# A change to a kernel

A Trainium2 kernel in raw Bass. Each change is traced through the code before it is run; then its result is given, and at the end why.

## The inputs

From the reference program:

~~~python
kernel_name = 'mk_lm_tower_d1_tok_ids1024_r4_0212c5'
~~~

The reference program's inputs, by name, type and shape:

~~~text
x: int32 [64, 128]
L0_tok_level_emb: float32 [32, 256]
L0_attn_Wq: float32 [256, 256]
L0_attn_Wkv: float32 [512, 256]
L0_attn_Wproj: float32 [256, 256]
L0_attn_bproj: float32 [256]
L0_ffn_gate_w: float32 [8, 256]
L0_ffn_gate_b: float32 [8]
L0_ffn_expert_w: float32 [8, 256, 256]
L0_ffn_expert_b: float32 [8, 256]
~~~

## The kernel

This version passes the check below. Parts that the changes do not touch are left out, as marked.

~~~python
from contextlib import ExitStack
import concourse.bass as bass
from concourse import mybir
F32, BF16 = mybir.dt.float32, mybir.dt.bfloat16
I8, I16, I32 = mybir.dt.int8, mybir.dt.int16, mybir.dt.int32
ALU = mybir.AluOpType
ACT = mybir.ActivationFunctionType
AX = mybir.AxisListType
B, N, C = 64, 128, 256
L, H, D = 32, 16, 16
E, K = 8, 2
SCALE_EMB, EPS = 0.15, 1e-5
OPEN, CLOSE = (40, 91, 123), (41, 93, 125)
QF = 16.0
KC = C // 128
H4 = H // 4
YT = E // 2
GB = 8
NG = B // GB
GS = 32
NT = NG * GS // 128
QG = NG // NT
S = NG * GS
NPASS = GB * L // GS
SLOTS = NT * YT
ROUNDS = GB // 2
FAR = 4096.0
def layer_kernel(nc, x, emb, wqT, wkT, wvT, wpT, bproj, gwT, gb, ew, eb, out, lev_dram):
    ctx = ExitStack()
    with ctx:
        def sb(name, shape, dt=F32):
            return ctx.enter_context(nc.sbuf_tensor(name, shape, dt))
        def sem(name):
            return ctx.enter_context(nc.semaphore(name))
        part_i = sb("part_i", [128, 1], I32)
        part_bits = sb("part_bits", [128, 5], I32)
# ... lines 37 to 46 stand in the diff
        ident = sb("ident", [128, 128], BF16)
# ... lines 48 to 60 stand in the diff
        w_f = {n: sb(f"w{n}_f", [128, KC, C]) for n in "kqvp"}
        w_8 = {n: sb(f"w{n}_8", [128, KC, C], I8) for n in "kqvp"}
        w_b = {n: sb(f"w{n}_b", [128, KC, C], BF16) for n in "kqvp"}
# ... lines 64 to 68 left out
        delta = sb("delta", [B, N])
        scan_in = sb("scan_in", [B, N, 2])
        scan_out = sb("scan_out", [B, N, 2])
        lev = sb("lev", [B, N], BF16)
        sid = sb("sid", [B, N], BF16)
# ... lines 74 to 79 stand in the diff
        deep = sb("deep", [1, 1], I32)
        levT = sb("levT", [128, B], BF16)
        onehot = sb("onehot", [128, 4, L, 16], BF16)
# ... lines 83 to 89 stand in the diff
        cnt2 = sb("cnt2", [128, NT, L], BF16)
        levB = sb("levB", [128, NT, GB * N], BF16)
        pick = sb("pick", [128, NT, GB, N])
# ... lines 93 to 95 left out
        xq = sb("xq", [L, C], BF16)
        xqT4 = sb("xqT4", [128, KC, 4, L], BF16)
        q8 = sb("q8", [128, KC, L], I8)
        k8 = sb("k8", [128, KC, L], I8)
# ... lines 100 to 108 stand in the diff
        ext = sb("ext", [128, NT, H, L])
        den = sb("den", [128, NT, H])
        rden = sb("rden", [128, NT, H])
        p16 = sb("p16", [128, NT, H, L], I16)
        pc = sb("pc", [128, NT, H, L], BF16)
        pcT = sb("pcT", [128, NT, H4, 128], BF16)
        z8 = sb("z8", [128, NT, KC, 128], I8)
        zq = sb("zq", [128, NT, KC, 128], BF16)
        st2 = sb("st2", [128, NT, 6])
# ... lines 118 to 124 stand in the diff
        lgm = sb("lgm", [128, NT, E])
        gt = sb("gt", [128, NT, E, E], BF16)
# ... lines 127 to 141 left out
        ps = ctx.enter_context(nc.psum_tensor("ps", [128, 8, 512], F32))
        bank = [ps[:, i, :] for i in range(8)]
# ... lines 144 to 146 left out
        ps_v = bank[5][:, 256:512]
        ps_levT = bank[3][:, 0:B // 2].bitcast(BF16)
        ps_cnt = bank[4][:, 0:16]
        ps_off = bank[5][0:B, 0:128]
        ps_end = bank[5][0:B, 128:129]
        ps_deep = bank[7][0:1, 128:129]
        ps_cntB = bank[6][0:B, 0:L]
        ps_s = bank[7][:, 0:128].rearrange("p (h l) -> p h l", h=4)
        ps_l = bank[5][:, 0:S]
        ps_cnt2 = bank[6][:, 0:NT * L].rearrange("p (t l) -> p t l", t=NT)
        ps_ex = ps[:, 0:4, 0:S]
        ps_pT = [bank[4 + half][:, 0:128].bitcast(BF16).rearrange("p (i s) -> p i s", i=2) for half in range(2)]
        ps_z = [bank[6 + t][:, 0:KC * 128].rearrange("p (k s) -> p k s", k=KC) for t in range(NT)]
        ps_h = [bank[t][:, 0:C] for t in range(NT)]
        ps_xT = [[bank[b][:, 0:128] for b in banks] for banks in ((2, 3), (3, 5))]
# ... lines 162 to 164 left out
        Y_BANK = (6, 2, 7, 6, 7, 1, 6, 7)
# ... lines 166 to 168 left out
        gw_in, gb_in, eb_in = sem("gw_in"), sem("gb_in"), sem("eb_in")
        ew_in = [sem(f"ew_in{n}") for n in range(YT)]
        lev_out, stored = sem("lev_out"), sem("stored")
        levB_in = [sem(f"levB_in{t}") for t in range(NT)]
# ... lines 173 to 179 stand in the diff
        hb_ready, selF_ready = sem("hb_ready"), sem("selF_ready")
        ve1_ready, xq_ready, xqT_ready = sem("ve1_ready"), sem("xq_ready"), sem("xqT_ready")
        lev_ready, used_ready, flag_ready, sid_ready = (
# ... lines 183 to 196 stand in the diff
        kept_ready, gsum_ready, grec_ready = sem("kept_ready"), sem("gsum_ready"), sem("grec_ready")
        w8_ready = {n: sem(f"w{n}8_ready") for n in "kqvp"}
        wb_ready = {n: sem(f"w{n}b_ready") for n in "kqvp"}
        kb_ready, s8_ready, s16_ready, pcT_ready = sem("kb_ready"), sem("s8_ready"), sem("s16_ready"), sem("pcT_ready")
# ... lines 201 to 206 stand in the diff
        xqT_ps, k_ps, q_ps, v_ps = sem("xqT_ps"), sem("k_ps"), sem("q_ps"), sem("v_ps")
        levT_ps, off_ps, deep_ps, cnt_ps, cntB_ps = (
            sem("levT_ps"), sem("off_ps"), sem("deep_ps"), sem("cnt_ps"), sem("cntB_ps"))
        s_ps, l_ps, cnt2_ps, ex_ps, pT_ps, z_ps = (
            sem("s_ps"), sem("l_ps"), sem("cnt2_ps"), sem("ex_ps"), sem("pT_ps"), sem("z_ps"))
        h_ps, xT_ps, lg_ps, gT_ps, bias_ps, y_ps, o_ps = (
# ... lines 213 to 220 left out
        WARM = 2, 2
# ... lines 222 to 271 left out
        def _(pool):
            p = nc.gpsimd
# ... lines 274 to 285 stand in the diff
                                channel_multiplier=-1).then_inc(below_half, 1)
            for i, m in enumerate((below, upto)):
# ... lines 288 to 306 stand in the diff
                for t in range(NT):
                    pool.wait_ge(ve2_ready, NT * blk + t + 1)
                    p.tensor_tensor(rs2[:, t:t + 1], ve2[:, t:t + 1], mhalf[:, :], ALU.pow).then_inc(rs2_ready, 1)
# ... lines 310 to 318 left out
        def _(act):
# ... lines 320 to 325 left out
            def to_bf16(n):
                act.wait_ge(w8_ready[n], 1)
                a.activation(w_b[n][:, :, :], w_8[n][:, :, :], ACT.Copy, scale=1 / QF).then_inc(wb_ready[n], 1)
# ... lines 329 to 335 left out
            a.activation(kb[:, :, :], k8[:, :, :], ACT.Copy, scale=1 / QF).then_inc(kb_ready, 1)
            act.wait_ge(q_ps, 1)
            a.activation(q8[:, :, :], ps_q, ACT.Copy, scale=QF).then_inc(q8_ready, 1)
            act.wait_ge(q8_ready, 1)
            a.activation(qb[:, :, :], q8[:, :, :], ACT.Copy, scale=1 / QF).then_inc(qb_ready, 1)
            to_int8("v")
            act.wait_ge(s_ps, 1)
            a.activation(s8[:, :, :], ps_s, ACT.Copy, scale=D ** -0.5 * QF).then_inc(s8_ready, 1)
            act.wait_ge(s8_ready, 1)
            a.activation(sb16[:, :, :], s8[:, :, :], ACT.Copy).then_inc(s16_ready, 1)
            def one_block(blk):
                first = isinstance(blk, int)
                act.wait_ge(ex_ps, blk + 1)
                for t in range(NT):
                    a.activation(ex[:, t].rearrange("p (i h) l -> p i (h l)", i=H4),
                                 ps_ex[:, :, 128 * t:128 * t + 128], ACT.Exp, scale=1 / QF).then_inc(ex_ready, 1)
                if first:
                    to_bf16("v")
# ... lines 354 to 360 stand in the diff
                        a.activation(pcT[:, t, 2 * half:2 * half + 2], ps_pT[half], ACT.Copy).then_inc(pcT_ready, 1)
                def values(t):
                    act.wait_ge(z_ps, NT * blk + t + 1)
                    a.activation(z8[:, t], ps_z[t], ACT.Copy).then_inc(z8_ready, 1)
                    act.wait_ge(z8_ready, NT * blk + t + 1)
                    a.activation(zq[:, t], z8[:, t], ACT.Copy, scale=1 / QF).then_inc(zq_ready, 1)
                def transposed(t):
                    for k in range(KC):
# ... lines 369 to 375 stand in the diff
                    a.activation(gateT[:, t], ps_gT[t], ACT.Copy).then_inc(gateT_ready, 1)
                def exponentials(t):
                    act.wait_ge(top_ready, NT * blk + t + 1)
                    a.activation(exg[:, t], lgm[:, t], ACT.Exp).then_inc(exg_ready, 1)
                def move(t, r):
                    for i in range(QG):
                        n = QG * (ROUNDS * t + r) + i
                        if by_act(n):
                            act.wait_ge(o_ps, n + 1)
                            b0 = GB * (QG * t + i) + 2 * r
                            a.activation(stage[:, b0:b0 + 2, :].rearrange("p b c -> p (b c)"), x_bank(t, r, i),
                                         ACT.Copy).then_inc(act_staged, 1)
                heads_down(0, range(1))
# ... lines 389 to 408 stand in the diff
            act.wait_ge(deep_ready, 1)
            more = act.value_load(deep[0:1, 0:1], min_val=0, max_val=B)
# ... lines 411 to 416 left out
        def _(dve):
            v = nc.vector
            done = [0]
            def mark(ins):
                done[0] += 1
                ins.then_inc(dve_s, 1)
                return done[0]
            def need(n):
# ... lines 425 to 448 stand in the diff
            need(d2)
            d3 = mark(v.scalar_tensor_tensor(delta[:, :], tok[:, :], float(CLOSE[0]), delta[:, :], ALU.is_equal, ALU.subtract))
            need(s2)
# ... lines 452 to 467 left out
            v.tensor_scalar(used[:, :], lev_max[:, 0:1].broadcast_to([B, 128]), 1.0, None, ALU.add).then_inc(used_ready, 1)
            dve.wait_ge(xqT_ps, 1)
            v.tensor_copy(xqT4[:, :, :, :], ps_xqT.rearrange("p k (a l) -> p k a l", a=1)
# ... lines 471 to 508 stand in the diff
                    dve.wait_ge(next_rows, 4 * blk)
                    owners(blk)
                if first:
# ... lines 512 to 517 left out
                if first:
                    dve.wait_ge(cnt_ps, 1)
                    v.tensor_tensor(cnt[:, :, :], ps_cnt.rearrange("p (a j) -> p a j", a=1).broadcast_to([128, 4, 16]),
                                    mask_v[:, :].rearrange("p (g a) -> p g a", a=1).broadcast_to([128, 4, 16]),
                                    ALU.mult).then_inc(cnt_ready, 1)
                    dve.wait_ge(bp_in, 16)
# ... lines 524 to 529 stand in the diff
                def probabilities(t):
                    n = NT * blk + t + 1
                    c = cnt2[:, t:t + 1, :].broadcast_to([128, H, L])
                    if t == 0:
# ... lines 534 to 561 stand in the diff
                                    .broadcast_to([128, H4, 4, D]), ALU.mult).then_inc(v_ready, 1)
# ... lines 563 to 569 stand in the diff
                    dve.wait_ge(st2_ready, NT * blk + t + 1)
                    if not first:
                        v.memset(tick[0:1, 0:1], 0.0)
# ... lines 573 to 580 stand in the diff
                        dve.wait_ge(levB_in[t], 16 * QG)
                    v.tensor_scalar(pick[:, t].rearrange("p j n -> p (j n)")[:, at], levB[:, t, at], lev_p[:, :], None,
                                    ALU.is_equal).then_inc(pick_ready, 1)
                def gating(t):
# ... lines 585 to 617 left out
                def combine(t, n):
                    s = YT * t + n
                    dve.wait_ge(y_ps, SLOTS * blk + s + 1)
                    for odd in range(2):
                        e = 2 * n + odd
                        at, y, g = acc[:, t, odd, :], bank[Y_BANK[s]][:, odd * C:(odd + 1) * C], gate_x[:, t, e:e + 1]
                        if e == 0:
                            dve.wait_ge(gate_ready, 2 * (NT * blk + t + 1))
                            ins = v.tensor_scalar(at, y, g, None, ALU.mult)
                        elif e == 1:
                            dve.wait_ge(h1_ready, NT * blk + t + 1)
                            ins = v.scalar_tensor_tensor(at, y, g, h1[:, t], ALU.mult, ALU.add)
                        else:
                            dve.wait_ge(y_read, E * (NT * blk + t) + e - 1)
                            if e == E - 2:
                                dve.wait_ge(biased, NT * blk + t + 1)
                            ins = v.scalar_tensor_tensor(at, y, g, at, ALU.mult, ALU.add)
                        ins.then_inc(y_read, 1)
# ... lines 636 to 643 left out
                def move(t, r):
                    for i in range(QG):
                        n = QG * (ROUNDS * t + r) + i
                        if first and by_act(n):
                            continue
                        dve.wait_ge(o_ps, MOVES * blk + n + 1)
                        b0 = GB * (QG * t + i) + 2 * r
                        at = stage[:, b0:b0 + 2, :].rearrange("p b c -> p (b c)")
                        if first:
                            v.tensor_copy(at, x_bank(t, r, i)).then_inc(dve_staged, 1)
                        else:
# ... lines 655 to 661 stand in the diff
                gating(0)
# ... lines 663 to 688 stand in the diff
            dve.wait_ge(deep_ready, 1)
            more = dve.value_load(deep[0:1, 0:1], min_val=0, max_val=B)
# ... lines 691 to 696 left out
        @block.tensor
        def _(pe):
# ... lines 699 to 705 stand in the diff
            pe.wait_ge(xq_ready, 1)
            for k in range(KC):
                ins = nc.tensor.transpose(ps_xqT[:, k, :], xq[:, k * 128:(k + 1) * 128], ident[0:L, 0:L])
# ... lines 709 to 714 left out
            for w, o, done in (("k", ps_k, k_ps), ("q", ps_q, q_ps)):
                pe.wait_ge(wb_ready[w], 1)
                for m in range(KC):
                    for k in range(KC):
                        ins = mm(o[:, m, :], w_b[w][:, k, m * 128:(m + 1) * 128], xqT4[:, k, 0, :],
                                 start=(k == 0), stop=(k == KC - 1))
                ins.then_inc(done, 1)
            def counts(j0, j1):
                for j in range(j0, j1):
# ... lines 724 to 739 stand in the diff
            def one_block(blk):
                first = isinstance(blk, int)
                if not first:
# ... lines 743 to 752 left out
                for i in range(H4):
                    q = slice(32 * i, 32 * i + 32)
                    for t in range(NT):
                        ins = mm(ps_ex[:, i, 128 * t:128 * t + 128], lsel[q, 128 * t:128 * t + 128],
# ... lines 757 to 763 left out
                for t in range(NT):
                    ins = mm(ps_cnt2[:, t, :], rows[:, 128 * t:128 * t + 128], cntB[:, :], start=True, stop=True)
                ins.then_inc(cnt2_ps, 1)
                def embedded(t):
                    mm(ps_h[t], selF[:, 128 * t:128 * t + 128], hb[:, :], start=True, stop=False, skip_group_check=True)
                if first:
                    pe.wait_ge(hb_ready, 1)
                pe.wait_ge(selF_ready, blk + 1)
# ... lines 772 to 789 stand in the diff
                                                  pc[:, t, 4 * i:4 * i + 4, :].rearrange("p h l -> p (h l)"), ident[:, :])
                        if i % 2:
                            ins.then_inc(pT_ps, 1)
# ... lines 793 to 822 stand in the diff
                        pe.wait_ge(gw_in, 16)
                    for k in range(KC):
# ... lines 825 to 830 stand in the diff
                    if first and t == 0:
                        pe.wait_ge(eb_in, 16)
                    pe.wait_ge(gateT_ready, NT * blk + t + 1)
                    mm(ps_bias[t], gateT[:, t], ebs[:, :], start=True, stop=True).then_inc(bias_ps, 1)
                def experts(t, n, ks=range(KC)):
                    s = YT * t + n
                    before = [m for m in range(s) if Y_BANK[m] == Y_BANK[s]]
                    if before and 0 in ks:
                        pe.wait_ge(y_read, E * NT * blk + 2 * (before[-1] + 1))
                    if s == 5 and 0 in ks:
                        pe.wait_ge(h1_ready, NT * (blk + 1))
                    if first and t == 0:
                        pe.wait_ge(ew_in[n], 16)
                    for k in ks:
                        if n == 0:
                            pe.wait_ge(xT_ready, KC * (NT * blk + t) + k + 1)
                        ins = mm(bank[Y_BANK[s]], xT[:, t, k, :], ews[:, n, k, :], start=(k == 0), stop=(k == KC - 1))
                    if KC - 1 in ks:
                        ins.then_inc(y_ps, 1)
                def expand(t, r):
# ... lines 851 to 862 left out
                    for half in range(2):
                        for i in range(QG):
                            q = slice(32 * i, 32 * i + 32)
                            ins = mm(x_bank(t, r, i)[:, half * C:(half + 1) * C], pick[q, t, 2 * r + half, :],
                                     res[q, t, :], start=True, stop=True)
# ... lines 868 to 908 stand in the diff
            more = pe.value_load(deep[0:1, 0:1], min_val=0, max_val=B)
            with pe.If(more > 0):
# ... lines 911 to 944 left out
~~~

## The check

Each version is built for the chip and then run in the instruction-level simulator with its race detector on. The run must end, and the outputs must be finite and agree with the reference within bounds. A version can fail by a data race, a semaphore race, a deadlock, NaN or inf, wrong values, a read of memory that it has not written, or a refusal by the build. The simulator fills memory that was never written with NaN and refuses most reads of bytes that still belong to an earlier tile.

## Change 1, to the kernel above

~~~diff
--- before.py
+++ after.py
@@ -37,10 +37,11 @@
         part_f = sb("part_f", [128, 5])
         lev_s = sb("lev_s", [128, 1])
         lev_p = sb("lev_p", [128, 1])
+        turn = sb("turn", [B, 1])
         last = sb("last", [B, 1])
         col = sb("col", [128, 128])
         scol = sb("scol", [128, NG, GS])
-        gcol = [sb(f"gcol_{i}", [B, NG, GS], BF16) for i in range(3)]
+        gcol = sb("gcol", [B, NG, GS])
         ones = sb("ones", [128, 128], BF16)
         below = [sb(f"below_{i}", [B, B], BF16) for i in range(2)]
         upto = [sb(f"upto_{i}", [B, B], BF16) for i in range(2)]
@@ -48,13 +49,12 @@
         identF = sb("identF", [128, 128])
         lower = sb("lower", [128, E, E], BF16)
         mask_v = sb("mask_v", [128, 4], BF16)
-        mask_k = sb("mask_k", [128, 8], BF16)
+        mask_k = sb("mask_k", [128, 2], BF16)
         rep = sb("rep", [128, L], BF16)
         zeros = sb("zeros", [B, 2 * N])
         mhalf = sb("mhalf", [128, 1])
         lev_table = sb("lev_table", [128, 1, L, 16], BF16)
         tick = sb("tick", [1, 1])
-        warm_up = sb("warm_up", [128, 512], BF16)
         tok = sb("tok", [B, N], I32)
         emb_s = sb("emb_s", [L, C])
         bp = sb("bp", [L, C])
@@ -74,6 +74,7 @@
         lev_max = sb("lev_max", [B, 1])
         used = sb("used", [B, 128], BF16)
         off = sb("off", [B, 1])
+        start = sb("start", [B, 1])
         end = sb("end", [B, 1])
         offB = sb("offB", [B, 128], BF16)
         deep_flag = sb("deep_flag", [B, 1], BF16)
@@ -83,7 +84,6 @@
         cnt = sb("cnt", [128, 4, 16], BF16)
         cntB = sb("cntB", [B, L], BF16)
         past = sb("past", [B, NG, GS], BF16)
-        begun = sb("begun", [B, NG, GS], BF16)
         bsel = sb("bsel", [B, NG, GS], BF16)
         lsel = sb("lsel", [128, S], BF16)
         selF = sb("selF", [L, S])
@@ -100,9 +100,15 @@
         v8 = sb("v8", [128, C], I8)
         qb = sb("qb", [128, KC, L], BF16)
         kb = sb("kb", [128, KC, L], BF16)
-        k_blk = sb("k_blk", [128, KC, 8, L], BF16)
+        k_blk = sb("k_blk", [128, KC, 2, L], BF16)
         v_blk = sb("v_blk", [128, H4, 4, D], BF16)
         hb = sb("hb", [L, C])
+        hb_copy = sb("hb_copy", [L, C])
+        hb_mean = sb("hb_mean", [L, 1])
+        hbc = sb("hbc", [L, C])
+        wp_sum = sb("wp_sum", [128, KC])
+        wp_mean = sb("wp_mean", [128, KC])
+        mean_parts = sb("mean_parts", [128, 2, KC], BF16)
         s8 = sb("s8", [128, 4, L], I8)
         sb16 = sb("sb16", [128, 4, L], BF16)
         ex = sb("ex", [128, NT, H, L])
@@ -118,7 +124,6 @@
         mv2 = sb("mv2", [128, NT, 2])
         ve2 = sb("ve2", [128, NT])
         rs2 = sb("rs2", [128, NT])
-        xc = sb("xc", [128, NT, C])
         xT = sb("xT", [128, NT, KC, 128])
         lg = sb("lg", [128, NT, E])
         ntop = sb("ntop", [128, NT])
@@ -173,7 +178,7 @@
         part_ready, col_ready, mhalf_ready = sem("part_ready"), sem("col_ready"), sem("mhalf_ready")
         scan_const, ones_ready = sem("scan_const"), sem("ones_ready")
         below_half, below_ready = sem("below_half"), sem("below_ready")
-        table_ready, scol_ready, gcol_step = sem("table_ready"), sem("scol_ready"), sem("gcol_step")
+        table_ready, scol_ready, gcol_ready = sem("table_ready"), sem("scol_ready"), sem("gcol_ready")
         rs1_ready, rs2_ready = sem("rs1_ready"), sem("rs2_ready")
         dve_s = sem("dve_s")
         ident_ready, identF_ready = sem("ident_ready"), sem("identF_ready")
@@ -183,14 +188,14 @@
             sem("lev_ready"), sem("used_ready"), sem("flag_ready"), sem("sid_ready"))
         levT_ready, onehot_ready, cnt_ready = sem("levT_ready"), sem("onehot_ready"), sem("cnt_ready")
         deep_ready, k_blk_ready, v_ready = sem("deep_ready"), sem("k_blk_ready"), sem("v_ready")
-        past_ready, begun_ready, bsel_ready, lsel_ready = (
-            sem("past_ready"), sem("begun_ready"), sem("bsel_ready"), sem("lsel_ready"))
+        past_ready, bsel_ready, lsel_ready = sem("past_ready"), sem("bsel_ready"), sem("lsel_ready")
+        tok_done, hi_ready, parts_ready = sem("tok_done"), sem("hi_ready"), sem("parts_ready")
         ext_ready, den_ready, rden_ready, p16_ready, pc_ready = (
             sem("ext_ready"), sem("den_ready"), sem("rden_ready"), sem("p16_ready"), sem("pc_ready"))
-        pick_ready, ve2_ready, xc_ready = sem("pick_ready"), sem("ve2_ready"), sem("xc_ready")
+        pick_ready, ve2_ready = sem("pick_ready"), sem("ve2_ready")
         top_ready, gate_ready, y_read = sem("top_ready"), sem("gate_ready"), sem("y_read")
         res_ready = sem("res_ready")
-        dve_staged, warm_ready, next_rows = sem("dve_staged"), sem("warm_ready"), sem("next_rows")
+        dve_staged, next_rows = sem("dve_staged"), sem("next_rows")
         st2_ready, mv2_ready, lg_ready, ntop_ready, eq_ready, eql_ready, gts_ready, rank_ready = (
             sem("st2_ready"), sem("mv2_ready"), sem("lg_ready"), sem("ntop_ready"), sem("eq_ready"), sem("eql_ready"),
             sem("gts_ready"), sem("rank_ready"))
@@ -201,6 +206,7 @@
         k8_ready, q8_ready, qb_ready, v8_ready = sem("k8_ready"), sem("q8_ready"), sem("qb_ready"), sem("v8_ready")
         offB_ready, half_ready, biased = sem("offB_ready"), sem("half_ready"), sem("biased")
         cntB_ready, cnt2_ready = sem("cntB_ready"), sem("cnt2_ready")
+        hb_mean_ready, hbc_ready = sem("hb_mean_ready"), sem("hbc_ready")
         ex_ready, z8_ready, zq_ready, xT_ready = sem("ex_ready"), sem("z8_ready"), sem("zq_ready"), sem("xT_ready")
         exg_ready, gateT_ready, h1_ready, act_staged = (
             sem("exg_ready"), sem("gateT_ready"), sem("h1_ready"), sem("act_staged"))
@@ -274,12 +280,16 @@
             p.iota(part_i[:, :], pattern=[[0, 1]], base=0, channel_multiplier=1).then_inc(part_ready, 1)
             p.iota(col[:, :], pattern=[[1, 128]], base=0, channel_multiplier=0,
                    allow_small_or_imprecise_dtypes=True).then_inc(col_ready, 1)
-            p.memset(mhalf[:, :], -0.5).then_inc(mhalf_ready, 1)
             p.memset(ones[:, :], 1.0).then_inc(ones_ready, 1)
-            p.memset(warm_up[:, :], 0.0).then_inc(warm_ready, 1)
             p.memset(scan_in[:, :, 1], float(L - 1)).then_inc(scan_const, 1)
             p.memset(zeros[:, :], 0.0).then_inc(scan_const, 1)
+            p.memset(mhalf[:, :], -0.5).then_inc(mhalf_ready, 1)
+            p.iota(lev_table[:, :, :, :], pattern=[[0, 1], [1, L], [0, 16]], base=0, channel_multiplier=0,
+                   allow_small_or_imprecise_dtypes=True).then_inc(table_ready, 1)
+            p.iota(gcol[:, :, :], pattern=[[-GB * int(FAR), NG], [1, GS]], base=0, channel_multiplier=int(FAR),
+                   allow_small_or_imprecise_dtypes=True).then_inc(gcol_ready, 1)
             pool.wait_ge(ones_ready, 1)
+            pool.wait_ge(tok_done, 1)
             o = ones[0:B, 0:B]
             for m, first in ((below, -1), (upto, 0)):
                 p.affine_select(m[0][:, :], o, pattern=[[8, 8], [1, 8]], compare_op=ALU.is_ge, fill=0.0, base=first,
@@ -288,19 +298,9 @@
                 pool.wait_ge(below_half, i + 1)
                 p.affine_select(m[1][:, :], m[0][:, :], pattern=[[-8, 8], [0, 8]], compare_op=ALU.is_ge, fill=0.0, base=0,
                                 channel_multiplier=1).then_inc(below_ready, 1)
-            p.iota(lev_table[:, :, :, :], pattern=[[0, 1], [1, L], [0, 16]], base=0, channel_multiplier=0,
-                   allow_small_or_imprecise_dtypes=True).then_inc(table_ready, 1)
             pool.wait_ge(mhalf_ready, 1)
             pool.wait_ge(ve1_ready, 1)
             p.tensor_tensor(rs1[:, :], ve1[:, :], mhalf[0:L, :], ALU.pow).then_inc(rs1_ready, 1)
-            p.iota(gcol[0][:, :, :], pattern=[[0, NG], [1, GS]], base=0, channel_multiplier=0,
-                   allow_small_or_imprecise_dtypes=True).then_inc(gcol_step, 1)
-            pool.wait_ge(gcol_step, 1)
-            p.affine_select(gcol[1][:, :, :], gcol[0][:, :, :], pattern=[[-8, NG], [0, GS]], compare_op=ALU.is_ge,
-                            fill=-512.0, base=0, channel_multiplier=1).then_inc(gcol_step, 1)
-            pool.wait_ge(gcol_step, 2)
-            p.affine_select(gcol[2][:, :, :], gcol[1][:, :, :], pattern=[[8, NG], [0, GS]], compare_op=ALU.is_ge,
-                            fill=-512.0, base=7, channel_multiplier=-1).then_inc(gcol_step, 1)
             p.iota(scol[:, :, :], pattern=[[0, NG], [1, GS]], base=0, channel_multiplier=0,
                    allow_small_or_imprecise_dtypes=True).then_inc(scol_ready, 1)
             def one_block(blk):
@@ -354,7 +354,15 @@
                     to_int8("p")
                     act.wait_ge(v_ps, 1)
                     a.activation(v8[:, :], ps_v, ACT.Copy, scale=QF).then_inc(v8_ready, 1)
-                    to_bf16("p")
+                    act.wait_ge(w8_ready["p"], 1)
+                    for k in range(KC):
+                        a.activation(w_b["p"][:, k, :], w_8["p"][:, k, :], ACT.Copy, scale=1 / QF,
+                                     accum_out=wp_sum[:, k:k + 1]).then_inc(wb_ready["p"], 1)
+                    act.wait_ge(hb_ready, 1)
+                    a.activation(hb_copy[:, :], hb[:, :], ACT.Copy, scale=-1 / C, accum_out=hb_mean[:, :])\
+                        .then_inc(hb_mean_ready, 1)
+                    act.wait_ge(hb_mean_ready, 1)
+                    a.activation(hbc[:, :], hb[:, :], ACT.Identity, bias=hb_mean[:, :]).then_inc(hbc_ready, 1)
                 def heads_down(t, halves):
                     for half in halves:
                         act.wait_ge(pT_ps, 2 * (NT * blk + t) + half + 1)
@@ -369,7 +377,7 @@
                         act.wait_ge(xT_ps, KC * (NT * blk + t) + k + 1)
                         a.activation(xT[:, t, k], ps_xT[t][k], ACT.Copy).then_inc(xT_ready, 1)
                 def residual(t):
-                    act.wait_ge(xc_ready, NT * blk + t + 1)
+                    act.wait_ge(st2_ready, NT * blk + t + 1)
                     a.activation(h1[:, t], ps_h[t], ACT.Copy).then_inc(h1_ready, 1)
                 def gates(t):
                     act.wait_ge(gT_ps, NT * blk + t + 1)
@@ -389,20 +397,20 @@
                 values(0)
                 transposed(0)
                 residual(0)
+                heads_down(1, range(2))
                 exponentials(0)
-                heads_down(1, range(2))
                 values(1)
                 gates(0)
                 transposed(1)
                 residual(1)
+                exponentials(1)
                 if first:
                     move(0, 0)
-                exponentials(1)
-                if first:
-                    for r in range(1, ROUNDS):
-                        move(0, r)
+                    move(0, 1)
                 gates(1)
                 if first:
+                    move(0, 2)
+                    move(0, 3)
                     for r in range(ROUNDS):
                         move(1, r)
             one_block(0)
@@ -425,24 +433,26 @@
                 dve.wait_ge(dve_s, n)
             dve.wait_ge(part_ready, 1)
             for n, (value, op) in enumerate(((127, ALU.bitwise_and), (31, ALU.bitwise_and), (5, ALU.logical_shift_right),
-                                             (4, ALU.logical_shift_right), (7, ALU.bitwise_and))):
+                                             (16, ALU.bitwise_and), (7, ALU.bitwise_and))):
                 bits = mark(v.tensor_scalar(part_bits[:, n:n + 1], part_i[:, :], value, None, op))
             need(bits)
             need(mark(v.tensor_copy(part_f[:, :], part_bits[:, :])))
             dve.wait_ge(col_ready, 1)
             v.tensor_scalar(ident[:, :], col[:, :], part_f[:, 0:1], None, ALU.is_equal).then_inc(ident_ready, 1)
+            v.tensor_scalar(turn[:, :], part_f[0:B, 4:5], FAR, None, ALU.mult)
             v.tensor_scalar(last[:, :], part_f[0:B, 4:5], 7.0, FAR, ALU.is_equal, ALU.mult)
             v.tensor_copy(lev_s[:, :], part_f[:, 1:2])
             v.tensor_copy(lev_p[:, :], part_f[:, 1:2])
             v.tensor_scalar(mask_v[:, :], col[:, 0:4], part_f[:, 2:3], None, ALU.is_equal)
-            v.tensor_scalar(mask_k[:, :], col[:, 0:8], part_f[:, 3:4], None, ALU.is_equal)
+            v.tensor_scalar(mask_k[:, 0:1], part_f[:, 3:4], 8.0, None, ALU.is_lt)
+            v.tensor_scalar(mask_k[:, 1:2], part_f[:, 3:4], 8.0, None, ALU.is_ge)
             masks = mark(v.tensor_scalar(rep[:, :], col[:, 0:L], part_f[:, 1:2], None, ALU.is_equal))
             dve.wait_ge(tok_in, 16)
             d0 = mark(v.tensor_scalar(tok91[:, :], tok[:, :], ~32, None, ALU.bitwise_and))
-            d1 = mark(v.tensor_scalar(delta[:, :], tok[:, :], float(OPEN[0]), float(1 - L), ALU.is_equal, ALU.add))
+            v.tensor_scalar(delta[:, :], tok[:, :], float(OPEN[0]), float(1 - L), ALU.is_equal, ALU.add).then_inc(tok_done, 1)
             dve.wait_ge(emb_in, 16)
             s1 = mark(v.bn_stats(st1[:, :], emb_s[:, :]))
-            need(d1)
+            dve.wait_ge(tok_done, 1)
             d2 = mark(v.scalar_tensor_tensor(delta[:, :], tok91[:, :], float(OPEN[1]), delta[:, :], ALU.is_equal, ALU.add))
             need(s1)
             s2 = mark(v.bn_aggr(mv1[:, :], st1[:, :]))
@@ -471,38 +481,37 @@
                           .broadcast_to([128, KC, 4, L])).then_inc(xqT_ready, 1)
             dve.wait_ge(levT_ps, 1)
             v.tensor_copy(levT[:, :], ps_levT).then_inc(levT_ready, 1)
+            dve.wait_ge(levT_ready, 1)
+            dve.wait_ge(table_ready, 1)
+            def one_hot(j):
+                v.tensor_tensor(onehot[:, :, :, j], levT[:, :].rearrange("p (g a j) -> p g a j", g=4, a=1)[:, :, :, j]
+                                .broadcast_to([128, 4, L, 8]), lev_table[:, :, :, j].broadcast_to([128, 4, L, 8]),
+                                ALU.is_equal).then_inc(onehot_ready, 1)
+            one_hot(slice(0, 8))
             dve.wait_ge(off_ps, 1)
-            v.tensor_copy(off[:, :], ps_off[:, 0:1])
-            o1 = mark(v.tensor_scalar(end[:, :], ps_end, last[:, :], None, ALU.add))
+            v.tensor_scalar(start[:, :], ps_off[:, 0:1], turn[:, :], None, ALU.add)
+            o1 = mark(v.scalar_tensor_tensor(end[:, :], ps_end, turn[:, :], last[:, :], ALU.add, ALU.add))
             v.tensor_copy(offB[:, :], ps_off).then_inc(offB_ready, 1)
             need(o1)
             def owners(blk):
                 if isinstance(blk, int):
-                    dve.wait_ge(gcol_step, 3)
-                gc = gcol[2][:, :, :]
-                v.tensor_scalar(past[:, :, :], gc, end[:, 0:1], None, ALU.is_ge).then_inc(past_ready, 1)
-                v.tensor_scalar(begun[:, :, :], gc, off[:, 0:1], None, ALU.is_ge).then_inc(begun_ready, 1)
+                    dve.wait_ge(gcol_ready, 1)
+                v.tensor_scalar(past[:, :, :], gcol[:, :, :], end[:, 0:1], None, ALU.is_ge).then_inc(past_ready, 1)
                 dve.wait_ge(past_ready, blk + 1)
-                dve.wait_ge(begun_ready, blk + 1)
-                v.tensor_tensor(bsel[:, :, :], begun[:, :, :], past[:, :, :], ALU.subtract).then_inc(bsel_ready, 1)
-            def one_hot(j):
-                v.tensor_tensor(onehot[:, :, :, j], levT[:, :].rearrange("p (g a j) -> p g a j", g=4, a=1)[:, :, :, j]
-                                .broadcast_to([128, 4, L, 8]), lev_table[:, :, :, j].broadcast_to([128, 4, L, 8]),
-                                ALU.is_equal).then_inc(onehot_ready, 1)
+                v.scalar_tensor_tensor(bsel[:, :, :], gcol[:, :, :], start[:, 0:1], past[:, :, :], ALU.is_ge, ALU.subtract)\
+                    .then_inc(bsel_ready, 1)
             owners(0)
-            dve.wait_ge(levT_ready, 1)
-            dve.wait_ge(table_ready, 1)
-            one_hot(slice(0, 8))
             dve.wait_ge(kb_ready, 1)
             need(masks)
-            v.tensor_tensor(k_blk[:, :, :, :], kb[:, :, :].rearrange("p k (h l) -> p k h l", h=1).broadcast_to([128, KC, 8, L]),
-                            mask_k[:, :].rearrange("p (k h l) -> p k h l", k=1, l=1).broadcast_to([128, KC, 8, L]),
+            v.tensor_tensor(k_blk[:, :, :, :], kb[:, :, :].rearrange("p k (h l) -> p k h l", h=1).broadcast_to([128, KC, 2, L]),
+                            mask_k[:, :].rearrange("p (k h l) -> p k h l", k=1, l=1).broadcast_to([128, KC, 2, L]),
                             ALU.mult).then_inc(k_blk_ready, 1)
             one_hot(slice(8, 16))
+            o2 = mark(v.tensor_scalar(off[:, :], start[:, :], turn[:, :], None, ALU.subtract))
             def one_block(blk):
                 first = isinstance(blk, int)
                 if not first:
-                    v.tensor_scalar(off[:, :], off[:, :], float(-GS), None, ALU.add).then_inc(next_rows, 1)
+                    v.tensor_scalar(start[:, :], start[:, :], float(-GS), None, ALU.add).then_inc(next_rows, 1)
                     v.tensor_scalar(end[:, :], end[:, :], float(-GS), None, ALU.add).then_inc(next_rows, 1)
                     v.tensor_scalar(lev_s[:, :], lev_s[:, :], float(-GS), None, ALU.add).then_inc(next_rows, 1)
                     v.tensor_scalar(lev_p[:, :], lev_p[:, :], float(GS), None, ALU.add).then_inc(next_rows, 1)
@@ -524,6 +533,7 @@
                     v.scalar_tensor_tensor(hb[:, :], emb_s[:, :], SCALE_EMB, bp[:, :], ALU.mult, ALU.add).then_inc(hb_ready, 1)
                     dve.wait_ge(cntB_ps, 1)
                     v.tensor_copy(cntB[:, :], ps_cntB).then_inc(cntB_ready, 1)
+                    need(o2)
                     v.tensor_scalar(sid[:, :], scan_out[:, :, 1], off[:, 0:1], None, ALU.add).then_inc(sid_ready, 1)
                 dve.wait_ge(cnt2_ps, blk + 1)
                 v.tensor_scalar(cnt2[:, :, :], ps_cnt2, 1 / QF, None, ALU.mult).then_inc(cnt2_ready, 1)
@@ -534,28 +544,24 @@
                         dve.wait_ge(cnt2_ready, blk + 1)
                     dve.wait_ge(ex_ready, n)
                     v.tensor_tensor(ext[:, t], ex[:, t], c, ALU.mult).then_inc(ext_ready, 1)
-                    if first and t == 0:
-                        v.tensor_scalar(deep_flag[:, :], lev_max[:, :], off[:, 0:1], float(GS), ALU.add, ALU.is_ge)\
-                            .then_inc(flag_ready, 1)
                     dve.wait_ge(ext_ready, n)
                     v.tensor_reduce(den[:, t], ext[:, t], axis=AX.X, op=ALU.add).then_inc(den_ready, 1)
                     dve.wait_ge(den_ready, n)
                     v.reciprocal(rden[:, t], den[:, t]).then_inc(rden_ready, 1)
-                    if t == 1:
-                        row_stats(0)
-                        centre(0)
                     dve.wait_ge(rden_ready, n)
-                    v.tensor_tensor(p16[:, t], ex[:, t], rden[:, t].rearrange("p (h l) -> p h l", l=1)
-                                    .broadcast_to([128, H, L]), ALU.mult).then_inc(p16_ready, 1)
+                    for half in range(2):
+                        hs = slice(half * H // 2, (half + 1) * H // 2)
+                        v.tensor_tensor(p16[:, t, hs], ex[:, t, hs], rden[:, t, hs].rearrange("p (h l) -> p h l", l=1)
+                                        .broadcast_to([128, H // 2, L]), ALU.mult).then_inc(p16_ready, 1)
                 def counted(t):
-                    dve.wait_ge(p16_ready, NT * blk + t + 1)
-                    v.tensor_tensor(pc[:, t], p16[:, t], cnt2[:, t:t + 1, :].broadcast_to([128, H, L]), ALU.mult)\
-                        .then_inc(pc_ready, 1)
+                    for half in range(2):
+                        hs = slice(half * H // 2, (half + 1) * H // 2)
+                        dve.wait_ge(p16_ready, 2 * (NT * blk + t) + half + 1)
+                        v.tensor_tensor(pc[:, t, hs], p16[:, t, hs], cnt2[:, t:t + 1, :].broadcast_to([128, H // 2, L]),
+                                        ALU.mult).then_inc(pc_ready, 1)
                 probabilities(0)
                 counted(0)
                 if first:
-                    dve.wait_ge(deep_ps, 1)
-                    v.tensor_copy(deep[:, :], ps_deep).then_inc(deep_ready, 1)
                     dve.wait_ge(v8_ready, 1)
                     v.tensor_tensor(v_blk[:, :, :, :], v8[:, :].rearrange("p (i b d) -> p i b d", i=H4, b=4),
                                     mask_v[:, :].rearrange("p (i b d) -> p i b d", i=1, d=1)
@@ -563,7 +569,14 @@
                 dve.wait_ge(pT_ps, 2 * NT * blk + 2)
                 v.tensor_copy(pcT[:, 0, 2:4], ps_pT[1]).then_inc(half_ready, 1)
                 if first:
-                    v.tensor_scalar(identF[:, :], col[:, :], part_f[:, 0:1], None, ALU.is_equal).then_inc(identF_ready, 1)
+                    dve.wait_ge(wb_ready["p"], KC)
+                    v.tensor_scalar(wp_mean[:, :], wp_sum[:, :], -1 / C, None, ALU.mult)
+                    v.tensor_scalar(mean_parts[:, 0, :], wp_sum[:, :], -1 / C, None, ALU.mult).then_inc(hi_ready, 1)
+                    v.tensor_scalar(deep_flag[:, :], lev_max[:, :], off[:, 0:1], float(GS), ALU.add, ALU.is_ge)\
+                        .then_inc(flag_ready, 1)
+                    dve.wait_ge(hi_ready, 1)
+                    v.tensor_tensor(mean_parts[:, 1, :], wp_mean[:, :], mean_parts[:, 0, :], ALU.subtract)\
+                        .then_inc(parts_ready, 1)
                 def row_stats(t):
                     dve.wait_ge(h_ps, NT * blk + t + 1)
                     v.bn_stats(st2[:, t], ps_h[t]).then_inc(st2_ready, 1)
@@ -573,8 +586,6 @@
                     v.bn_aggr(mv2[:, t], st2[:, t]).then_inc(mv2_ready, 1)
                     dve.wait_ge(mv2_ready, NT * blk + t + 1)
                     v.tensor_scalar(ve2[:, t:t + 1], mv2[:, t, 1:2], EPS, None, ALU.add).then_inc(ve2_ready, 1)
-                def centre(t):
-                    v.tensor_scalar(xc[:, t], ps_h[t], mv2[:, t, 0:1], None, ALU.subtract).then_inc(xc_ready, 1)
                 def picks(t, half):
                     at = slice(half * GB * N // 2, (half + 1) * GB * N // 2)
                     if first and half == 0:
@@ -655,7 +666,11 @@
                             v.tensor_tensor(at, at, x_bank(t, r, i), ALU.add).then_inc(dve_staged, 1)
                 probabilities(1)
                 counted(1)
-                if first:
+                row_stats(0)
+                if first:
+                    dve.wait_ge(deep_ps, 1)
+                    v.tensor_copy(deep[:, :], ps_deep).then_inc(deep_ready, 1)
+                    v.tensor_scalar(identF[:, :], col[:, :], part_f[:, 0:1], None, ALU.is_equal).then_inc(identF_ready, 1)
                     v.tensor_tensor(lower[:, :, :], col[:, 0:E].rearrange("p (a f) -> p a f", a=1)
                                     .broadcast_to([128, E, E]), col[:, 0:E].rearrange("p (e a) -> p e a", a=1)
                                     .broadcast_to([128, E, E]), ALU.is_lt)
@@ -663,26 +678,25 @@
                 picks(0, 0)
                 combine(0, 0)
                 picks(0, 1)
+                combine(0, 1)
                 row_stats(1)
-                centre(1)
-                combine(0, 1)
                 combine(0, 2)
                 bias(0)
                 combine(0, 3)
                 result(0)
+                gating(1)
                 move(0, 0)
-                gating(1)
                 picks(1, 0)
+                combine(1, 0)
                 move(0, 1)
-                combine(1, 0)
                 picks(1, 1)
                 combine(1, 1)
                 move(0, 2)
                 combine(1, 2)
-                move(0, 3)
                 bias(1)
                 combine(1, 3)
                 result(1)
+                move(0, 3)
                 for r in range(ROUNDS):
                     move(1, r)
             one_block(0)
@@ -699,7 +713,8 @@
             mm = nc.tensor.matmul
             def warm(n, b):
                 for _ in range(n):
-                    mm(bank[b], ident[:, :], warm_up[:, :], start=True, stop=True)
+                    mm(bank[b].rearrange("p (a c) -> p a c", a=4), ident[:, :],
+                       ones[:, :].rearrange("p (a c) -> p a c", a=1).broadcast_to([128, 4, 128]), start=True, stop=True)
             pe.wait_ge(ident_ready, 1)
             pe.wait_ge(lev_ready, 1)
             nc.tensor.transpose(ps_levT, lev[:, :], ident[0:B, 0:B]).then_inc(levT_ps, 1)
@@ -724,16 +739,19 @@
                     ins = mm(ps_cnt[:, j:j + 1], onehot[:, :, :, :].rearrange("p g l j -> p (g l) j")[:, :, j],
                              ones[:, 0:1], start=True, stop=True)
                 return ins
+            pe.wait_ge(onehot_ready, 1)
+            pe.wait_ge(ones_ready, 1)
+            counts(0, 8)
             pe.wait_ge(bsel_ready, 1)
             pe.wait_ge(offB_ready, 1)
             mm(ps_l, offB[:, :], bsel[:, :, :].rearrange("p g s -> p (g s)"), start=True, stop=True).then_inc(l_ps, 1)
-            pe.wait_ge(onehot_ready, 1)
-            counts(0, 8)
             pe.wait_ge(qb_ready, 1)
             pe.wait_ge(k_blk_ready, 1)
-            for i in range(4):
-                ins = mm(ps_s[32 * i:32 * i + 32], qb[:, i // 2, :], k_blk[:, i // 2, 4 * (i % 2):4 * (i % 2) + 4, :],
-                         start=True, stop=True)
+            for k in range(KC):
+                for a in range(4):
+                    i, q = 2 * k + a // 2, slice(32 * a, 32 * a + 32)
+                    ins = mm(ps_s[32 * i:32 * i + 32, 2 * (a % 2):2 * (a % 2) + 2, :], qb[q, k, :], k_blk[q, k, :, :],
+                             start=True, stop=True)
             ins.then_inc(s_ps, 1)
             pe.wait_ge(onehot_ready, 2)
             counts(8, 16).then_inc(cnt_ps, 1)
@@ -772,18 +790,23 @@
                 pe.wait_ge(ex_ready, NT * (blk + 1))
                 embedded(0)
                 if first:
-                    pe.wait_ge(flag_ready, 1)
-                    mm(ps_deep, deep_flag[:, :], ones[0:B, 0:1], start=True, stop=True).then_inc(deep_ps, 1)
                     pe.wait_ge(wb_ready["v"], 1)
                     for k in range(KC):
                         ins = mm(ps_v, xqT4[:, k, :, :].rearrange("p a l -> p (a l)"), w_b["v"][:, k, :],
                                  start=(k == 0), stop=(k == KC - 1))
                     ins.then_inc(v_ps, 1)
-                    pe.wait_ge(warm_ready, 1)
-                    warm(WARM[0], 4)
+                def embedded_down(t):
+                    if first and t == 0:
+                        pe.wait_ge(hbc_ready, 1)
+                    if t == 1:
+                        pe.wait_ge(lg_ready, NT * blk + 1)
+                    for m in range(KC):
+                        mm(ps_xT[t][m], hbc[:, 128 * m:128 * m + 128], selF[:, 128 * t:128 * t + 128], start=True, stop=False,
+                           skip_group_check=True)
                 def heads_down(t):
-                    pe.wait_ge(pc_ready, NT * blk + t + 1)
                     for i in range(H4):
+                        if i % 2 == 0:
+                            pe.wait_ge(pc_ready, 2 * (NT * blk + t) + i // 2 + 1)
                         if first and t == 0 and i == 2:
                             pe.wait_ge(v8_ready, 1)
                         ins = nc.tensor.transpose(ps_pT[i // 2][:, i % 2, :],
@@ -793,30 +816,32 @@
                 def values(t):
                     pe.wait_ge(pcT_ready, (2 * NT - 1) * blk + 2 * t + 1)
                     pe.wait_ge(half_ready, blk + 1)
-                    if first and t == 0:
-                        pe.wait_ge(v_ready, 1)
-                        pe.wait_ge(deep_ready, 1)
+                    if first:
+                        pe.wait_ge(v_ready, 1) if t == 0 else pe.wait_ge(deep_ready, 1)
                     for i in range(H4):
                         at = 64 * (i % 2)
                         ins = mm(ps_z[t][at:at + 64, i // 2, :], v_blk[:, i].rearrange("p a d -> p (a d)"), pcT[:, t, i, :],
                                  start=True, stop=True)
                     ins.then_inc(z_ps, 1)
-                def project(t):
+                def project_down(t):
                     pe.wait_ge(zq_ready, NT * blk + t + 1)
                     if first and t == 0:
-                        pe.wait_ge(wb_ready["p"], 1)
+                        pe.wait_ge(wb_ready["p"], KC)
+                        pe.wait_ge(parts_ready, 1)
+                    for m in range(KC):
+                        for k in range(KC):
+                            mm(ps_xT[t][m], w_b["p"][:, k, 128 * m:128 * m + 128], zq[:, t, k, :], start=False, stop=False,
+                               skip_group_check=True)
+                        for part in range(2):
+                            for k in range(KC):
+                                ins = mm(ps_xT[t][m], mean_parts[:, part, k:k + 1].broadcast_to([128, 128]), zq[:, t, k, :],
+                                         start=False, stop=(part == 1 and k == KC - 1), skip_group_check=True)
+                        ins.then_inc(xT_ps, 1)
+                def project(t):
                     for k in range(KC):
                         ins = mm(ps_h[t], zq[:, t, k, :], w_b["p"][:, k, :], start=False, stop=(k == KC - 1),
                                  skip_group_check=True)
                     ins.then_inc(h_ps, 1)
-                def transposed(t):
-                    pe.wait_ge(xc_ready, NT * blk + t + 1)
-                    if first and t == 0:
-                        pe.wait_ge(identF_ready, 1)
-                    if t == 1:
-                        pe.wait_ge(xT_ready, KC * (NT * blk + t))
-                    for k in range(KC):
-                        nc.tensor.transpose(ps_xT[t][k], xc[:, t, k * 128:(k + 1) * 128], identF[:, :]).then_inc(xT_ps, 1)
                 def logits(t):
                     pe.wait_ge(xT_ready, KC * (NT * blk + t + 1))
                     if first and t == 0:
@@ -825,6 +850,8 @@
                         ins = mm(ps_lg[t], xT[:, t, k, :], gw[:, k, :], start=(k == 0), stop=(k == KC - 1))
                     ins.then_inc(lg_ps, 1)
                 def gates(t):
+                    if first and t == 0:
+                        pe.wait_ge(identF_ready, 1)
                     pe.wait_ge(gate_ready, 2 * (NT * blk + t) + 1)
                     nc.tensor.transpose(ps_gT[t], gate[:, t], identF[:, :]).then_inc(gT_ps, 1)
                 def bias(t):
@@ -868,41 +895,45 @@
                             if half == 1:
                                 ins.then_inc(o_ps, 1)
                 k0, k1 = range(1), range(1, KC)
+                embedded_down(0)
+                if first:
+                    warm(WARM[0], 4)
                 heads_down(0)
                 values(0)
-                embedded(1)
+                if first:
+                    pe.wait_ge(flag_ready, 1)
+                    mm(ps_deep, deep_flag[:, :], ones[0:B, 0:1], start=True, stop=True).then_inc(deep_ps, 1)
+                    warm(WARM[1], 5)
+                project_down(0)
                 project(0)
-                if first:
-                    warm(WARM[1], 2)
-                transposed(0)
                 experts(0, 0, k0)
+                heads_down(1)
+                experts(0, 0, k1)
                 logits(0)
-                experts(0, 0, k1)
-                heads_down(1)
                 experts(0, 1, k0)
                 values(1)
+                embedded(1)
                 experts(0, 1, k1)
-                gates(0)
+                embedded_down(1)
+                project_down(1)
                 project(1)
                 experts(0, 2, k0)
+                gates(0)
+                experts(0, 2, k1)
                 bias(0)
-                experts(0, 2, k1)
-                experts(0, 3, k0)
-                transposed(1)
-                experts(0, 3, k1)
+                experts(0, 3)
                 logits(1)
                 experts(1, 0, k0)
                 expand(0, 0)
                 experts(1, 0, k1)
-                experts(1, 1, k0)
+                experts(1, 1)
                 expand(0, 1)
-                experts(1, 1, k1)
                 gates(1)
+                experts(1, 2)
                 expand(0, 2)
-                experts(1, 2)
-                expand(0, 3)
                 bias(1)
                 experts(1, 3)
+                expand(0, 3)
                 for r in range(ROUNDS):
                     expand(1, r)
             one_block(0)
~~~

### Trace

1. Hunks in order.
- Buffers: `turn`, `start`, fp32 `gcol`; `mask_k` and `k_blk` narrowed to 2; `hbc`, `wp_sum`, `mean_parts` and relatives added; `warm_up`, `begun`, `xc` removed.
- Semaphores: `gcol_ready`, `tok_done`, `hi_ready`, `parts_ready`, `hb_mean_ready`, `hbc_ready` added.
- Pool: `gcol` becomes one iota; a `tok_done` wait is added.
- ACT: `w_b["p"]` cast per k with `accum_out`; row mean of `hb`; `residual` gated by `st2_ready`; calls reordered.
- DVE: bit masks, owners, half-wise `p16`/`pc`, mean parts, moved `deep` and `identF`, reordered tail.
- PE: warm reads `ones`; early counts; scores as eight K=32 matmuls; `embedded_down`/`project_down` replace the transposes of `xc`; reordered tail.

2. Owners. `gcol` = 4096(p − 8g) + j; `start` = off + 4096(p&7). For p//8 = g, the test `gcol >= start` is j >= off. For p//8 > g, both tests are true and subtract to 0; for p//8 < g both are false. `end` adds 4096 at p&7 = 7, so the last row of a group never ends there. All values are below 2^24, hence exact in fp32. The iota step is −32768.

3. Is `start` visible when read? It carries no increment, but `o1` follows it on DVE and `need(o1)` precedes `owners(0)`. The Trainium skill (VectorE) says a same-engine read-after-write needs a semaphore; one increment on a later instruction of the strict FIFO serves here. `off` is marked `o2`, with `need(o2)` before `sid` and before `deep_flag`. `turn` is closed by the later `need(s1)`/`need(s2)` waits. Later blocks make four `next_rows` increments, with `start` replacing `off`.

4. Scores. `part_f[:,3]` is p&16, so column 0 of `mask_k` selects the even head of each 32 partitions and column 1 the odd one. For k, a: quadrant i = 2k + a//2, slots 2(a%2)..+1. a=0 gives heads 0,1; a=1 heads 2,3 in the same quadrant; a=3 heads 6,7 in quadrant i=1. This is the old layout, 4(i%2)+j.

5. Do a=0 and a=1 conflict? Both write bank 7, the same quadrant, from row tiles 0 and 32, with disjoint columns. The Trainium skill (PSUM) says different row tiles must not access one bank at the same time, and a collision was measured on silicon. The TensorE page says matmuls start and complete in program order, though tiles overlap in time. The accesses come from one engine queue. Whether the detector looks inside that queue is not shown; this remains a risk. Each matmul has `start=True` with no accumulation, so cleared bits cost nothing in values.

6. Early counts. `counts(0, 8)` writes bank 4 after `onehot_ready` 1 and `ones_ready`. DVE passes `one_hot` after copying `ps_xqT` and `ps_levT`. The dropped preceding waits were DVE ones on bank 5 data, and `ps_l` keeps `bsel_ready` and `offB_ready`. DVE's `off_ps` wait comes after `one_hot`; the offsets matmul lies in left-out lines before the counts.

7. Mean algebra. `hb_copy` is scaled by −1/C and its accumulator gives −mean(hb); `hbc` = hb − mean. `wp_sum` sums w/16 over output columns; `mean_parts` is −sum/C split into high and low bf16. `ps_xT[t][m]` therefore gets hbc·sel + Wᵀz − mean(Wᵀz), the old `xc` transposed. `wp_mean` precedes the `hi_ready` instruction on DVE, and `hi_ready` is waited before the subtraction. `wb_ready["p"]` reaches 2, and both visible waits ask for KC = 2.

8. Banks for t=0. `embedded_down(0)` starts banks 2 and 3 after `ex_ready` 2, so `ps_ex` has been read. Warm-up in bank 4 follows consumed counts. Warm-up in bank 5 follows `values(0)`, which waits `half_ready` 1 (the copy of `ps_pT[1]`) and `v_ready` (hence `v8`, hence `ps_v` read). The `deep` matmul goes to bank 7; `values(1)` waits `deep_ready` before writing there. No start in banks 2 or 3 intervenes before `project_down(0)`.

9. Banks for t=1. `embedded_down(1)` starts banks 3 and 5. ACT's read of bank 3 is covered by `xT_ready` 2, waited in `experts(0,0)`; `ps_pT[1]` by `pcT_ready` 3 in `values(1)`; the logits by `lg_ready` 1. The exact `ps_lg`, `ps_gT` and `ps_bias` banks are left out. `gates(0)` now follows `project_down(1)`. ACT runs `gates(0)` before `transposed(1)`, so it waits for that transpose before reading xT of t=1.

10. `ps_h[0]` readers: DVE `bn_stats`, then ACT's `residual` after `st2_ready`; they do not overlap. With `centre` gone DVE reads it no more. `experts` in bank 1 (s=5) wait for `h1_ready` 2.

11. Half counters. `p16_ready` reaches 1,2 for t=0 and 3,4 for t=1; the waits are 2(NT·blk+t)+half+1. `pc_ready` matches: PE waits 1,2 then 3,4. In block 1 they run 5..8.

12. Deadlock, first part. Pool waits `tok_done`; DVE reaches it with `part_ready`, `col_ready` and the token load, all earlier. ACT waits `hb_ready`, made by DVE before `cnt2`. PE waits `hbc_ready`, then `pc_ready`. DVE waits `pT_ps` 2, then `wb_ready["p"]` 2, and signals the flag and `parts_ready`. PE waits the flag after `values(0)`, then `parts_ready`. DVE reaches `row_stats(0)` after `counted(1)`; `project(0)` needs none of those.

13. Deadlock, tail. ACT `exponentials(0)` needs `gating(0)`, whose `logits(0)` precede `values(1)`. `row_stats(1)` needs `project(1)`, before `gates(0)`. `experts(1,0)` needs `y_read` 6 from `combine(0,2)`. `gates(1)` needs `gating(1)`, before `move(0,0)` on DVE. ACT makes moves 0 and 1 before `gates(1)`, and PE expands 0 and 1 before it. `bias(1)` follows `expand(0,2)`; DVE's `move(0,2)` needs only that expand. The order is acyclic on the printed lines; waits inside `expand` are left out.

14. Operands. `ones` broadcasts with step 0 as the moving operand; `mean_parts` broadcasts as stationary with a step of 0, within the fast-weight-load range. DVE's `scalar_tensor_tensor` on `ps_end` has one PSUM tensor. `hbc` and `selF` are both fp32, and the bf16 pair accumulates into the same fp32 bank. No illegal operand appears.

15. Weighing. No certain fault emerged. The riskiest access is the score matmul pair in one bank and quadrant from two row tiles; single-queue program order with disjoint columns is what closes it for the check. The next risk is the hidden gate banks. The forecast is a pass, with a bank conflict as the main alternative.

Verdict before the run: it passes the check (chance of passing: 70 in 100).

### Result

The version failed with a data race.

~~~text
PsumBankConflict: PSUM bank conflict (core 0): PE WRITE(ps) and the earlier PE WRITE(ps) both use PSUM bank 7, partitions 0-31, and nothing orders them: the earlier instruction is PE instruction #23 and engine PE is only synchronized with PE instructions through #13. PSUM collision: two Tensor Engine matmuls from different row tiles (stationary operands at SBUF partitions 0 and 32, tiling mode 32x32) write the same PSUM bank quadrant (partitions 0-31 and 0-31) without ordering. The PE array runs different row tiles of one tiling mode concurrently; on trn2 this is NRT error 1004 (PSUM_COLLISION) at 4 or more fp32 columns per matmul and silently wrong sums at 1-2 columns.
Prior Instruction I-1157 :  PE Matmult wait:S[k_blk_ready]>=1 out=[dt.float32@ps_set+3584:[[4096, 32], [1, 64]]] in=[dt.bfloat16@k_blk_set:[[128, 32], [1, 64]], dt.bfloat16@qb_set:[[64, 32], [1, 32]]] start_tensor_calc=True stop_tensor_calc=True tile_size=(32, 32) tile_position=(0, 0) 
Current Instruction I-1158 :  PE Matmult out=[dt.float32@ps_set+3648:[[4096, 32], [1, 64]]] in=[dt.bfloat16@k_blk_set+4096:[[128, 32], [1, 64]], dt.bfloat16@qb_set+2048:[[64, 32], [1, 32]]] start_tensor_calc=True stop_tensor_calc=True tile_size=(32, 32) tile_position=(32, 0) 
  Fil
~~~

## Trying a fix

Step 5 found it: I-1157 (a=0, row tile 0) and I-1158 (a=1, row tile 32) write bank 7, partitions 0-31, while PE is synchronized only through #13. Each odd `a` shares its quadrant with `a - 1`, so PE needs a completion wait between them.

~~~diff
--- before.py
+++ after.py
@@ -208,4 +208,5 @@
         cntB_ready, cnt2_ready = sem("cntB_ready"), sem("cnt2_ready")
         hb_mean_ready, hbc_ready = sem("hb_mean_ready"), sem("hbc_ready")
+        score_half = sem("score_half")
         ex_ready, z8_ready, zq_ready, xT_ready = sem("ex_ready"), sem("z8_ready"), sem("zq_ready"), sem("xT_ready")
         exg_ready, gateT_ready, h1_ready, act_staged = (
@@ -748,9 +749,14 @@
             pe.wait_ge(qb_ready, 1)
             pe.wait_ge(k_blk_ready, 1)
-            for k in range(KC):
-                for a in range(4):
-                    i, q = 2 * k + a // 2, slice(32 * a, 32 * a + 32)
-                    ins = mm(ps_s[32 * i:32 * i + 32, 2 * (a % 2):2 * (a % 2) + 2, :], qb[q, k, :], k_blk[q, k, :, :],
-                             start=True, stop=True)
+            for odd in range(2):
+                if odd:
+                    pe.wait_ge(score_half, 1)
+                for k in range(KC):
+                    for a in (odd, odd + 2):
+                        i, q = 2 * k + a // 2, slice(32 * a, 32 * a + 32)
+                        ins = mm(ps_s[32 * i:32 * i + 32, 2 * (a % 2):2 * (a % 2) + 2, :], qb[q, k, :], k_blk[q, k, :, :],
+                                 start=True, stop=True)
+                if not odd:
+                    ins.then_inc(score_half, 1)
             ins.then_inc(s_ps, 1)
             pe.wait_ge(onehot_ready, 2)
~~~

The four matmuls with even `a` write four different quadrants, and so do the four with odd `a`. Matmuls complete in order, so one increment on the fourth covers the first group before the second starts. `s_ps` still reaches 1 after all eight, and the score layout is unchanged. The wait depends only on earlier PE work and cannot deadlock. The main risk is a second fault that stopping here hid, in the reordered tail or the unprinted gate banks. Chance of passing: 70 in 100.

The patched version passed the check.

The pass confirms that one completion wait between the even-`a` and odd-`a` matmuls closes the conflict; the patched version was not run on a chip. Within each group two row tiles still write bank 7 with no wait between them, but in different quadrants. The vendor guide that the PSUM page quotes words its rule by bank; the collisions between row tiles that the page reports as measured, and the check's message, are by bank and quadrant. The patch cures the fault. It gives up the overlap of the odd group with the even one and adds a semaphore, while the K=32 matmuls and narrowed `k_blk` stay. Writing odd `a` to another bank, with the ACT read of `ps_s` reshaped, would be another place to mend.

## Why change 1 failed

The rule that decides is in the Trainium skill's PSUM page: different row tiles of one tiling mode must not write one bank and quadrant unordered, even at disjoint columns. The passing kernel issued K=128 matmuls with `qb[:, i // 2, :]`, so there was one row tile, and each matmul wrote its own quadrant. The failing version would be expected to fail on a chip too: the page reports error 1004 at 4 or more columns, and these write 64 (not run on a chip).

The trace in hindsight. Step 5 reached the right place, asking "Do a=0 and a=1 conflict?", and stated the PSUM page's prohibition. It then set the prohibition aside with "The accesses come from one engine queue", and step 15 let "single-queue program order with disjoint columns" close it.

Neither closes it. The TensorE page has matmuls of different row groups running concurrently with starts about 4 ns apart; in-order starts and ends do not separate their writes. The PSUM page measures collisions across row tiles, all of which come from that one engine, and calls for guarding by bank and quadrant, not by address. In-order completion helps here once PE waits on a completion increment, as it does in the patched version.

Step 5's "remains a risk" was the sounder reading; the forecast should have followed it. The counts in steps 9 and 13 that were rechecked, `pcT_ready` 3 and `y_read` 6, hold.

To carry over. When a full-height matmul is split into K=32 row tiles, list the bank and 32-partition quadrant each tile writes. Two row tiles of one tiling mode that share one with no completion wait or explicit drain between them can collide in PSUM whatever their columns, and TensorE queue order does not keep them apart.
